# Retimed softmax, scatter and store work in the fused attention and expert kernel: Pool load moved, stores to the output freed of mutual order

A Trainium2 kernel in Tile, reviewed for correctness before it was run.

## The reference

~~~python
import numpy as np
import jax
import jax.numpy as jnp
def _softmax(x, axis=-1):
    return jax.nn.softmax(x, axis=axis)
def _gelu(x):
    return jax.nn.gelu(x, approximate=True)
def _silu(x):
    return jax.nn.silu(x)
def _sigmoid(x):
    return jax.nn.sigmoid(x)
def _layernorm(x, axis=-1, eps=1e-05):
    m = jnp.mean(x, axis=axis, keepdims=True)
    v = jnp.var(x, axis=axis, keepdims=True)
    return (x - m) / jnp.sqrt(v + eps)
def _scatter_add(tgt, idx, src, axis=0):
    return tgt.at[idx].add(src)
def _segment_sum(src, seg, n):
    return jax.ops.segment_sum(src, seg, n)
kernel_name = 'mk_seq_postln_d1_jaxref_r4_a7640d'
def setup_inputs(seed: int=0):
    np.random.seed(seed)
    _w = jnp.asarray
    def _L0_attn_setup():
        import jax, jax.numpy as jnp
        import numpy as np
        B, S, D, H = (2, 512, 512, 16)
        HD = D // H
        key = jax.random.key(seed)
        kx, kq, kk, kv, ko = jax.random.split(key, 5)
        scale = 1.0 / np.sqrt(D)
        return {'x': jax.random.normal(kx, (B, S, D), dtype=jnp.float32), 'wq': jax.random.normal(kq, (D, D), dtype=jnp.float32) * scale, 'wk': jax.random.normal(kk, (D, D), dtype=jnp.float32) * scale, 'wv': jax.random.normal(kv, (D, D), dtype=jnp.float32) * scale, 'wo': jax.random.normal(ko, (D, D), dtype=jnp.float32) * scale}
    _L0_attn_in = _L0_attn_setup()
    def _L0_ffn_setup():
        import jax, jax.numpy as jnp
        import numpy as np
        RANK = 64
        SCALING = 1.0 / RANK
        TEMPERATURE = 1.0
        key = jax.random.key(seed)
        k_x, k_a, k_b, k_w = jax.random.split(key, 4)
        B_, S, D = (4, 512, 512)
        E, R, O = (8, RANK, 512)
        x = jax.random.normal(k_x, (B_, S, D), dtype=jnp.float32)
        A = jax.random.normal(k_a, (E, R, D), dtype=jnp.float32) * (1.0 / np.sqrt(D))
        Bw = jax.random.normal(k_b, (E, O, R), dtype=jnp.float32) * 0.02
        Wr = jax.random.normal(k_w, (E, D), dtype=jnp.float32) * (1.0 / np.sqrt(D))
        br = jnp.zeros((E,), dtype=jnp.float32)
        return {'x': x, 'A': A, 'B': Bw, 'Wr': Wr, 'br': br}
    _L0_ffn_in = _L0_ffn_setup()
    _d = {'L0_attn_x': _L0_attn_in['x'], 'L0_attn_wq': _L0_attn_in['wq'], 'L0_attn_wk': _L0_attn_in['wk'], 'L0_attn_wv': _L0_attn_in['wv'], 'L0_attn_wo': _L0_attn_in['wo'], 'L0_ffn_A': _L0_ffn_in['A'], 'L0_ffn_B': _L0_ffn_in['B'], 'L0_ffn_Wr': _L0_ffn_in['Wr'], 'L0_ffn_br': _L0_ffn_in['br']}
    _x0 = _d['L0_attn_x']
    _d['L0_attn_x'] = jax.random.normal(jax.random.fold_in(jax.random.key(seed), 1), (4, 1024, 512), dtype=_x0.dtype)
    del _x0
    return _d
def reference(L0_attn_x, L0_attn_wq, L0_attn_wk, L0_attn_wv, L0_attn_wo, L0_ffn_A, L0_ffn_B, L0_ffn_Wr, L0_ffn_br):
    def _L0_attn_ref(x, wq, wk, wv, wo):
        import jax, jax.numpy as jnp
        import numpy as np
        B, S, D, H = (2, 512, 512, 16)
        HD = D // H
        bsz, seqlen, dim = x.shape
        xq = (x @ wq.T).reshape(bsz, seqlen, H, HD)
        xk = (x @ wk.T).reshape(bsz, seqlen, H, HD)
        xv = (x @ wv.T).reshape(bsz, seqlen, H, HD)
        scores = jnp.einsum('bqhd,bkhd->bhqk', xq, xk)
        probs = jax.nn.softmax(scores.astype(jnp.float32), axis=-1).astype(xq.dtype)
        out = jnp.einsum('bhqk,bkhd->bqhd', probs, xv).reshape(bsz, seqlen, dim)
        return out @ wo.T
    def _L0_ffn_ref(x, A, B, Wr, br):
        import jax, jax.numpy as jnp
        import numpy as np
        RANK = 64
        SCALING = 1.0 / RANK
        TEMPERATURE = 1.0
        batch, seq, d = x.shape
        E, out_dim = (B.shape[0], B.shape[1])
        x_flat = x.reshape(-1, d)
        logits = (x_flat @ Wr.T + br) / TEMPERATURE
        probs = jax.nn.softmax(logits, axis=-1)
        expert_idx = jnp.argmax(probs, axis=-1)
        expert_weight = jnp.max(probs, axis=-1)
        h = jnp.einsum('nd,erd->ner', x_flat, A)
        y = jnp.einsum('ner,eor->neo', h, B) * SCALING
        sel = jnp.take_along_axis(y, expert_idx[:, None, None], axis=1)[:, 0, :]
        out_flat = sel * expert_weight[:, None]
        return out_flat.reshape(batch, seq, out_dim)
    x = L0_attn_x
    x = _layernorm(x + _L0_attn_ref(x, L0_attn_wq, L0_attn_wk, L0_attn_wv, L0_attn_wo), axis=-1)
    x = _layernorm(x + _L0_ffn_ref(x, L0_ffn_A, L0_ffn_B, L0_ffn_Wr, L0_ffn_br), axis=-1)
    return x
_drawn_inputs = setup_inputs
def setup_inputs(seed=0):
    import zlib
    import numpy as np
    out = dict(_drawn_inputs(seed))
    spreads = {'L0_ffn_br': (0.0, 0.8)}
    factors = {'L0_ffn_A': 8.0, 'L0_ffn_B': 8.0, 'L0_ffn_Wr': 8.0}
    for name, (base, spread) in spreads.items():
        noise = np.random.default_rng([zlib.crc32(name.encode()), seed]).standard_normal(out[name].shape)
        drawn = base * np.exp(spread * noise) if base else spread * noise
        out[name] = jnp.asarray(drawn.astype(out[name].dtype))
    for name, factor in factors.items():
        out[name] = (out[name] * factor).astype(out[name].dtype)
    return out
~~~

## The kernel before

This version passed the check below.

Parts that the change does not touch are left out, as marked.

~~~python
from contextlib import ExitStack
import concourse.bass as bass
import concourse.tile as tile
from concourse import mybir
from concourse.bass import ts
from concourse.masks import make_identity
from concourse._compat import with_exitstack
F32 = mybir.dt.float32
BF16 = mybir.dt.bfloat16
I32 = mybir.dt.int32
U32 = mybir.dt.uint32
AF = mybir.ActivationFunctionType
ALU = mybir.AluOpType
AX = mybir.AxisListType
PSUM = bass.MemoryType.PSUM
P = 128
HD = 32
GH = P // HD
QC = 256
NP = 3
EPS = 1e-5
def keep_order(tc):
    last = {}
    for i in list(tc.nc.cur_bb.bb.instructions):
        if i.engine in last:
            tc.add_manual_dep(
# ... lines 27 to 50 left out
):
    nc = tc.nc
    pe, act, dve, pool, sync = nc.tensor, nc.scalar, nc.vector, nc.gpsimd, nc.sync
    B, S, D = x.shape
    E = wr.shape[1]
    C = D // P
    NK = S // P
    NQ = S // QC
    TQ = QC // P
    NS = 2 * NK
    KP = NK // 2
    HT = NK // 2
    TS = 2 * HT
    H2 = D // 2
    R = rank
    NT = S // P
    NX = 2 * NT
    W = D + 2
    NOWHERE = 1 << 20
    assert P == 2 * R and NX == 2 * E and NT + E - 1 <= NX and NS == NQ * KP == 2 * TS and E * R == D
    scaling = 1.0 / rank
    const = ctx.enter_context(tc.tile_pool(name="const", bufs=1))
    work = ctx.enter_context(tc.tile_pool(name="work", bufs=2))
    dram = ctx.enter_context(tc.tile_pool(name="dram", bufs=1, space=bass.MemoryType.DRAM))
    psum = ctx.enter_context(tc.tile_pool(name="psum", bufs=1, space=PSUM))
    banks = [psum.tile([P, 512], F32, tag=f"bank{i}", name=f"bank{i}") for i in range(8)]
# ... lines 77 to 80 left out
    def weight(name, src, more=0):
        w = const.tile([P, C, src.shape[1] + more], F32, tag=name, name=name)
        rows = src.rearrange("(c p) o -> p c o", p=P)
        return w, lambda eng, cols: eng.dma_start(w[:, :, cols], rows[:, :, cols])
    def load_xt(b, n):
        t = work.tile([P, C, QC], F32, tag="xT", name="xT", bufs=3)
# ... lines 87 to 97 left out
    ident = const.tile([P, P], F32, tag="ident", name="ident")
    make_identity(nc, ident)
    ident_b = const.tile([P, P], BF16, tag="ident_b", name="ident_b")
    pool.tensor_copy(ident_b, ident)
    ones_b = const.tile([P, P], BF16, tag="ones_b", name="ones_b")
    pool.memset(ones_b, 1.0)
    ones = const.tile([P, HD], F32, tag="ones", name="ones")
    pool.memset(ones, 1.0)
    power = const.tile([P, TQ], F32, tag="power", name="power")
    pool.memset(power, -0.5)
    rev = const.tile([P, TQ, E], F32, tag="rev", name="rev")
    for e in range(E):
        pool.memset(rev[:, :, e], float(E - e))
    before_f = work.tile([P, P], F32, tag="hT", name="before_f")
# ... lines 112 to 121 left out
    before = const.tile([P, P], BF16, tag="before", name="before")
    pool.tensor_copy(before, before_f)
    upto = const.tile([P, 2 * E, E], F32, tag="upto", name="upto")
# ... lines 125 to 129 left out
    full = const.tile([P, NT], F32, tag="full", name="full")
    for m in range(NT):
        pool.memset(full[:, m : m + 1], float(P * m))
    order = const.tile([P, NX], F32, tag="order", name="order")
    for j in range(NX):
        pool.memset(order[:, j : j + 1], float(j))
    place_of = const.tile([P, B * NT], I32, tag="place_of", name="place_of")
    pool.iota(place_of, pattern=[[P, B * NT]], base=0, channel_multiplier=1)
    nothing = const.tile([P, W], F32, tag="nothing", name="nothing")
    pool.memset(nothing, 0.0)
    pool.memset(nothing[:, D + 1 :].bitcast(I32), NOWHERE)
    sorted_x = [dram.tile([NX * P, W], F32, tag=f"sorted{b}", name=f"sorted{b}") for b in range(B - 1)]
    spread_m = [const.tile([P, HT, GH, HD], BF16, tag=f"sm{i}", name=f"sm{i}") for i in range(2)]
    spread_from = [const.tile([P, HT, GH, 2], F32, tag=f"sf{i}", name=f"sf{i}") for i in range(2)]
    for t in spread_m + spread_from:
        pool.memset(t, 0.0)
    pick_f = work.tile([P, GH, HD], F32, tag="hT", name="pick_f")
# ... lines 147 to 157 left out
    pick = const.tile([P, GH, HD], BF16, tag="pick", name="pick")
    pool.tensor_copy(pick, pick_f)
    junk = const.tile([P, 2, 512], BF16, tag="junk", name="junk")
    expand_f = work.tile([E, E, R], F32, tag="probs", name="expand_f", bufs=KP)
# ... lines 162 to 171 left out
    expand = const.tile([E, E * R], BF16, tag="expand", name="expand")
# ... lines 173 to 175 left out
    br_sb = const.tile([P, E], F32, tag="br", name="br_sb")
    nc.gpsimd.dma_start(br_sb, br.to_broadcast((P, E)))
    def split(n, parts, name):
        pool.tensor_copy(parts[0], n)
        r = n
        for i in range(1, NP):
            rest = work.tile(list(n.shape), F32, tag=name, name=name, bufs=2)
# ... lines 183 to 186 left out
    U = len(units)
    LAST = U - C
# ... lines 189 to 192 left out
    maxima = [(maxima[s - s % TS + s % 2 * KP + s % TS // 2], s % 2 * KP + s % TS // 2) for s in range(len(maxima))]
    def summed_early(s):
        return s % TS >= KP
    qT, kT, vS, mT, aT, top, sums, room, probs, dens, both = ({} for _ in range(11))
# ... lines 197 to 205 left out
    def load_wt(h):
        half_wt[h] = work.tile([P, C, 2 * P], F32, tag="hT", name="wt")
# ... lines 208 to 223 left out
    def project_q(u, x):
# ... lines 225 to 227 left out
        qT[u, x.n] = work.tile([P, QC], F32, tag="q", name="q", bufs=4 * NQ)
        dve.tensor_copy(qT[u, x.n], ps)
    def project_k(u, x):
        if x.n == 0:
            kT[u] = work.tile([P, S], F32, tag="k", name="k", bufs=5)
# ... lines 233 to 236 left out
    def project_v(h, x, t):
        if x.n == 0 and t == 0:
            vS[x.b, h] = work.tile([P, NK, H2 + E], F32, tag="v", name="v", bufs=3)
        ps = bank()[:, : H2 + (E if h else 0)]
        for c in range(C):
            pe.matmul(ps, x.x[:, c, ts(t, P)], wv_sb[:, c, columns(h)], start=(c == 0), stop=(c == C - 1))
        dve.tensor_copy(vS[x.b, h][:, x.n * TQ + t, : H2 + (E if h else 0)], ps)
    def scores(s):
        (u, t, n), at = maxima[s]
        i, here = divmod(s, TS)
        at //= 2
        if here == 0:
            top[i] = work.tile([P, HT, GH, 2], F32, tag="top", name="top")
            sums[i] = work.tile([P, TQ, GH, 2], F32, tag="sums", name="sums")
        tiles = [bank() for _ in range(GH)]
        q = qT[u, t // TQ]
        for j, ps in enumerate(tiles):
            r = slice(j * HD, (j + 1) * HD)
            pe.matmul(ps, q[r, ts(t % TQ, P)], kT[u][r, ts(n, 512)], start=True, stop=True)
        for j, ps in enumerate(tiles):
            dve.tensor_reduce(top[i][:, at, j, n : n + 1], ps, axis=AX.X, op=ALU.max, negate=True)
        if at >= TQ:
            for j, ps in enumerate(tiles):
                act.activation(
                    junk[:, j % 2, :],
                    ps,
                    AF.Exp,
                    bias=top[i][:, at, j, n : n + 1],
                    accum_out=sums[i][:, at - TQ, j, n : n + 1],
                )
        if here == TS - 1:
            m = spread_from[i % 2]
            less = work.tile([P, TQ, GH, 2], F32, tag="less", name="less")
            dve.tensor_reduce(m[:, :, :, 0], top[i], axis=AX.X, op=ALU.min)
            dve.tensor_sub(less, m[:, TQ:, :, 0:1].to_broadcast((P, TQ, GH, 2)), top[i][:, TQ:])
            act.activation(less, less, AF.Exp)
            room[i] = m, less
    def invert(i):
        m, less = room[i]
        dve.tensor_mul(less, less, sums[i])
        dve.tensor_reduce(m[:, TQ:, :, 1], less, axis=AX.X, op=ALU.add)
        dve.reciprocal(m[:, TQ:, :, 1], m[:, TQ:, :, 1])
        split(m, [spread_m[i % 2][:, :, :, p : 2 * NP : NP] for p in range(NP)], "mrest")
    def turn_m(i):
        ps = bank()
        for t in range(HT):
            pe.matmul(
                ps[:, ts(t, P)],
                spread_m[i % 2][:, t, :, :].rearrange("p j i -> p (j i)"),
                ident_b,
                start=True,
                stop=True,
            )
        mT[i] = work.tile([P, HT * P], BF16, tag="mT", name="mT", bufs=3)
        act.copy(mT[i], ps)
    def weigh(s):
        u, c, kp = weights[s]
        m = mT[s // TS][:, ts(s % TS // KP, QC)]
        tiles = [bank() for _ in range(GH)]
        rows = [slice(j * HD, (j + 1) * HD) for j in range(GH)]
        for j, ps in enumerate(tiles):
            r = slice(j * HD, j * HD + NP)
            pe.matmul(
                ps.rearrange("p (k q) -> p k q", q=QC),
                ones_b[r, :],
                m[r, :].unsqueeze(1).to_broadcast((NP, 2, QC)),
                start=True,
                stop=False,
            )
        for k in range(2):
            for r, ps in zip(rows, tiles):
                pe.matmul(
                    ps[:, ts(k, QC)],
                    kT[u][r, ts(2 * kp + k, P)],
                    qT[u, c][r, :],
                    start=False,
                    stop=(k == 1),
                )
        pr = work.tile([P, 2, GH, QC], F32, tag="probs", name="probs", bufs=KP)
        probs[u, c, kp] = pr
        for j, ps in enumerate(tiles):
            act.activation(pr[:, :, j, :], ps.rearrange("p (k q) -> p k q", q=QC), AF.Exp)
        if not summed_early(s):
            now = [pr[:, k].rearrange("p j q -> p (j q)") for k in range(2)]
            if kp == 0:
                dens[u, c] = work.tile([P, GH * QC], F32, tag="dens", name="dens", bufs=1)
                pool.tensor_add(dens[u, c], now[0], now[1])
            else:
                for w in now:
                    pool.tensor_add(dens[u, c], dens[u, c], w)
    def settle(s):
        u, c, _ = weights[s]
        b, g = units[u]
        ps = bank()[:, :QC]
        for j in range(GH):
            pe.matmul(ps[j * HD : (j + 1) * HD, :], ones, dens[u, c][:, ts(j, QC)], start=True, stop=True)
        dve.reciprocal(ps, ps)
        aT[b, g, c] = work.tile([P, QC], F32, tag="aT", name="aT", bufs=15)
        dve.tensor_mul(aT[b, g, c], ps, both[u, c])
    def combine(s):
        u, c, _ = weights[s]
        b, g = units[u]
        if summed_early(s):
            ps = bank()[:, :QC]
            for j in range(GH):
                pe.matmul(
                    ps[j * HD : (j + 1) * HD, :],
                    pick[:, j, :],
                    mT[s // TS][:, ts(s % TS // KP, QC)],
                    start=True,
                    stop=True,
                )
            inv = work.tile([P, QC], F32, tag="inv", name="inv", bufs=1)
            dve.tensor_copy(inv, ps)
        ps = bank()[:, :QC]
        v = vS[b, g // 2]
        for k in range(NK):
            for j in range(GH):
                col = (g % 2) * P + j * HD
                pe.matmul(
                    ps[j * HD : (j + 1) * HD, :],
                    v[:, k, col : col + HD],
                    probs[u, c, k // 2][:, k % 2, j, :],
                    start=(k == 0),
                    stop=(k == NK - 1),
                )
        if summed_early(s):
            aT[b, g, c] = work.tile([P, QC], F32, tag="aT", name="aT", bufs=15)
            dve.tensor_mul(aT[b, g, c], ps, inv)
        else:
            both[u, c] = work.tile([P, QC], F32, tag="both", name="both", bufs=1)
            act.copy(both[u, c], ps)
    out_rows = out.rearrange("b s d -> (b s) d")
    def finish_stats(mv):
        rs = work.tile([P, 2, TQ], F32, tag="rs", name="rs", bufs=4)
        var = work.tile([P, TQ], F32, tag="var", name="var")
        pool.tensor_scalar_add(var, mv[:, :, 1], EPS)
        pool.tensor_tensor(rs[:, 0], var, power, ALU.pow)
        pool.tensor_tensor(rs[:, 1], mv[:, :, 0], rs[:, 0], ALU.mult)
        return rs
    def stats(mv, i, h):
        st = work.tile([P, 6], F32, tag="st", name="st")
        dve.bn_stats(st, h)
        dve.bn_aggr(mv[:, i, :], st)
        dve.tensor_scalar_mul(mv[:, i, 0:1], mv[:, i, 0:1], -1.0)
    def apply(h, rs, i, eng=pool):
        scale, shift = rs[:, 0, i : i + 1], rs[:, 1, i : i + 1]
        if eng is act:
            act.activation(h, h, AF.Identity, bias=shift, scale=scale)
        else:
            eng.tensor_scalar(h, h, scale, shift, ALU.mult, ALU.add)
    def finish_logits(raw, rs):
        every = (P, TQ, E)
        pool.tensor_tensor(raw, raw, rs[:, 0].unsqueeze(2).to_broadcast(every), ALU.mult)
        pool.tensor_tensor(raw, raw, br_sb.unsqueeze(1).to_broadcast(every), ALU.add)
    def choose(lg, one):
# ... lines 393 to 395 left out
        best = ps[:, 2 * TQ * E : 2 * TQ * E + TQ]
        dve.tensor_reduce(best, lg, axis=AX.X, op=ALU.max)
        dve.tensor_sub(rest, lg, best.unsqueeze(2).to_broadcast(every))
        ex = work.tile([P, TQ, E], F32, tag="ex", name="ex")
        act.activation(ex, rest, AF.Exp)
        dve.scalar_tensor_tensor(pick, rest, 0.0, rev, ALU.is_equal, ALU.mult)
        first = work.tile([P, TQ], F32, tag="first", name="first")
        dve.tensor_reduce(first, pick, axis=AX.X, op=ALU.max)
        dve.tensor_tensor(one, pick, first.unsqueeze(2).to_broadcast(every), ALU.is_equal)
        return ex
    def weigh_choice(ex, gates):
        den = work.tile([P, TQ], F32, tag="den", name="den")
        dve.tensor_reduce(den, ex, axis=AX.X, op=ALU.add)
        dve.reciprocal(den, den)
        for i, g in enumerate(gates):
            dve.tensor_scalar_mul(g, den[:, i : i + 1], scaling)
    def add_projection(b, n, i, half, h, raw):
        ps = bank()[:, : H2 + (E if half else 0)]
        for c in range(C):
            pe.matmul(ps, aT[b, c, n][:, ts(i, P)], wo_sb[:, c, columns(half)], start=(c == 0), stop=(c == C - 1))
        h = h[:, ts(half, H2)]
        dve.tensor_add(h, ps[:, :H2], h)
        if half:
            dve.tensor_add(raw[:, i], ps[:, H2:], vS[b, 1][:, n * TQ + i, H2:])
    class After:
        def __init__(self, b):
            self.b = b
            self.h, self.mv, self.rs, self.raw, self.ex = {}, {}, {}, {}, {}
            self.x, self.xT, self.wa, self.wb, self.u, self.expert = {}, {}, {}, {}, {}, {}
            self.y_rs, self.scatters, self.steps = {}, [], []
        def load(self, n):
            for t in (TQ * n, TQ * n + 1):
                h = self.h[t] = work.tile([P, W], F32, tag="h", name="h", bufs=NT)
                sync.dma_start(h[:, :D], x[self.b, ts(t, P), :])
                col = self.b * NT + t
                pool.tensor_copy(h[:, D + 1 :].bitcast(I32), place_of[:, col : col + 1])
        def project(self, t, half):
            n, i = divmod(t, TQ)
            if half == 1 and i == 0:
                self.raw[n] = work.tile([P, TQ, E], F32, tag="raw", name="raw")
                self.mv[n] = work.tile([P, TQ, 2], F32, tag="mv", name="mv")
            add_projection(self.b, n, i, half, self.h[t], self.raw.get(n))
            if half == 0:
                return
            stats(self.mv[n], i, self.h[t][:, :D])
            if i == TQ - 1:
                self.rs[n] = finish_stats(self.mv[n])
                finish_logits(self.raw[n], self.rs[n])
        def norm(self, n):
            for i in range(TQ):
                apply(self.h[TQ * n + i][:, :D], self.rs[n], i)
        def choose(self, n):
            if n == 0:
                self.one = work.tile([P, NT + 1, E], BF16, tag="one", name="one", bufs=1)
# ... lines 450 to 453 left out
        def count(self):
# ... lines 455 to 465 left out
            at = [(NT + 1) * E]
            def room(n):
                at[0] += n
                return whole[:, at[0] - n : at[0]]
            tiles, place, slot, whose = room(E), room(2 * E), room(NT), room(NX)
            every = (P, NT, E)
            wide = work.tile([P, NX, E], F32, tag="wide", name="wide", bufs=1)
# ... lines 473 to 481 left out
            base = work.tile([P, E], F32, tag="base", name="base")
# ... lines 483 to 486 left out
            self.slot = work.tile([P, NT], U32, tag="slot_i", name="slot_i")
# ... lines 488 to 495 left out
            self.whose = work.tile([P, NX], I32, tag="whose_i", name="whose_i")
            dve.tensor_copy(self.whose, whose)
        def scatter(self, t):
            i = pool.indirect_dma_start(
                out=sorted_x[self.b],
# ... lines 501 to 509 left out
        def load_tokens(self, k):
            for i in range(2):
                self.x[k, i] = work.tile([P, W], F32, tag="h", name="x", bufs=NT)
                load = sync.dma_start(self.x[k, i], sorted_x[self.b][ts(2 * k + i, P), :]).ins
                for other in self.scatters:
                    tc.add_manual_dep(
# ... lines 516 to 520 left out
        def load_up(self, k):
            for i in range(2):
                j = 2 * k + i
                self.expert[j] = sync.value_load(self.whose[0:1, j : j + 1], min_val=0, max_val=E - 1)
                self.wa[k, i] = work.tile([P, C, R], F32, tag="wa", name="wa", bufs=4)
                sync.dma_start(self.wa[k, i], wa[bass.ds(self.expert[j], 1)].rearrange("e p c r -> (e p) c r"))
        def load_down(self, k):
            self.wb[k] = work.tile([P, D], F32, tag="wb", name="wb", bufs=2)
# ... lines 529 to 533 left out
        def turn_tokens(self, k):
            self.xT[k] = work.tile([P, TQ, C, P], F32, tag="hT", name="xsT")
# ... lines 536 to 540 left out
        def up(self, k):
            ps = bank()
            for c in range(C):
                for i in range(2):
                    pe.matmul(
                        ps[ts(i, R), :P], self.wa[k, i][:, c, :], self.xT[k][:, i, c, :], start=(c == 0), stop=(c == C - 1)
                    )
            self.u[k] = work.tile([P, P], F32, tag="u", name="u")
            act.copy(self.u[k], ps[:, :P])
        def down(self, k):
            tiles = [bank() for _ in range(2)]
            for i, ps in enumerate(tiles):
                pe.matmul(ps, self.u[k][ts(i, R), :], self.wb[k][ts(i, R), :], start=True, stop=True)
            for i, ps in enumerate(tiles):
                t = self.x[k, i]
                dve.scalar_tensor_tensor(t[:, :D], ps, t[:, D : D + 1], t[:, :D], ALU.mult, ALU.add)
        def weigh_y(self, k):
            mv = work.tile([P, TQ, 2], F32, tag="y_mv", name="y_mv")
# ... lines 559 to 561 left out
        def norm_y(self, k):
            for i in range(2):
                apply(self.x[k, i][:, :D], self.y_rs[k], i)
        def store(self, k):
            for i in range(2):
                t = self.x[k, i]
                pool.indirect_dma_start(
                    out=out_rows,
                    out_offset=bass.IndirectOffsetOnAxis(ap=t[:, D + 1 :].bitcast(U32), axis=0),
                    in_=t[:, :D],
                    in_offset=None,
                    bounds_check=B * S - 1,
                    oob_is_err=False,
                )
        def step(self, x):
            if 0 <= x - 1 < NT:
                self.up(x - 1)
            if 0 <= x - 2 < NT:
                self.down(x - 2)
            if x < NT:
                self.turn_tokens(x)
    places = {}
    class Last:
# ... lines 585 to 587 left out
        def load(self):
            for i in range(TQ):
                sync.dma_start(self.h[i], x[B - 1, ts(TQ * self.n + i, P), :])
        def add(self, mv, i):
            stats(mv, i, self.h[i])
            if i == TQ - 1:
                self.rs = finish_stats(mv)
        def project(self, i, half):
            if i == 0 and half == 0:
                self.raw = work.tile([P, TQ, E], F32, tag="raw", name="raw")
                self.mv = work.tile([P, TQ, 2], F32, tag="mv", name="mv")
            add_projection(B - 1, self.n, i, half, self.h[i], self.raw)
            if half == 0:
                return
            self.add(self.mv, i)
            if i == TQ - 1:
                finish_logits(self.raw, self.rs)
        def norm(self):
            for i in range(TQ):
                apply(self.h[i], self.rs, i, pool if self.n < NQ - 1 else act)
        def turn(self):
            self.hT = work.tile([P, C, QC], F32, tag="xT", name="lT", bufs=3)
            for i in range(TQ):
                ps = bank()
                for c in range(C):
                    pe.transpose(ps[:, ts(c, P)], self.h[i][:, ts(c, P)], ident)
                act.copy(self.hT[:, :, ts(i, P)], ps.rearrange("p (c q) -> p c q", q=P))
        def choose(self):
            self.one = work.tile([P, TQ, E], BF16, tag="one2", name="one2", bufs=1)
            self.ex = choose(self.raw, self.one)
        def weigh(self):
            self.gate = work.tile([P, TQ], F32, tag="gate", name="gate")
            weigh_choice(self.ex, [self.gate[:, i : i + 1] for i in range(TQ)])
        def turn_one(self):
            ps = bank()
            for i in range(TQ):
                pe.matmul(ps[:E, ts(i, P)], self.one[:, i, :], ident_b, start=True, stop=True)
            self.oT = work.tile([E, QC], BF16, tag="oT", name="oT", bufs=1)
            act.copy(self.oT, ps[:E, :QC])
        def up(self, k):
            if k == 0:
                self.u = work.tile([P, C, QC], F32, tag="xT", name="lu", bufs=3)
# ... lines 630 to 632 left out
            act.copy(self.u[:, k, :], ps)
        def mask(self):
            for k in range(0, C, 2):
                ps = bank()
                for i in range(2):
                    pe.matmul(ps[:, ts(i, QC)], expand[:, ts(k + i, P)], self.oT, start=True, stop=True)
                u = self.u[:, k : k + 2, :]
                dve.tensor_mul(u, ps.rearrange("p (i q) -> p i q", q=QC), u)
        def down(self, i, half):
            ps = bank()[:, :H2]
            for k in range(C):
                pe.matmul(
                    ps, self.u[:, k, ts(i, P)], places["wd"][:, k, ts(half, H2)], start=(k == 0), stop=(k == C - 1)
                )
            h = self.h[i][:, ts(half, H2)]
            dve.scalar_tensor_tensor(h, ps, self.gate[:, i : i + 1], h, ALU.mult, ALU.add)
            if half == 0:
                return
            if i == 0:
                self.mv = work.tile([P, TQ, 2], F32, tag="y_mv", name="y_mv2")
            self.add(self.mv, i)
        def finish(self):
            self.norm()
            for i in range(TQ):
                sync.dma_start(out[B - 1, ts(TQ * self.n + i, P), :], self.h[i])
    N = len(weights) + NS
    COST_S, COST_T, COST_AV = 4 * 512, 512 + 4 * 512, 4 * NK * QC
    HALF = 4 * C * QC
    SHORTEST = 8800
    pieces, loads = [], {}
    base = [0] * (N + 8 * NS)
    small = {i: [] for i in range(len(base))}
    ahead = {i: [] for i in range(len(base))}
    behind = {i: [] for i in range(len(base))}
    early = {i: [] for i in range(len(base))}
    busy = set()
    class Piece:
        def __init__(self, run, cost, first, last, after=(), load=None, then=(), kind=""):
            self.run, self.cost, self.first, self.last, self.kind = run, cost, first, last, kind
            self.after, self.load, self.then, self.step = after, load, then, None
            pieces.append(self)
        def ready(self, i):
            return self.first <= i and all(p.step is not None and p.step + gap <= i for p, gap in self.after)
    def later(i, cost, f, *args, where=small):
        base[i] += cost
        where[i].append(lambda: f(*args))
    def start_of(u):
        return NS * (u + 1)
    for i in range(len(weights)):
        base[i] += COST_S
        base[i + NS] += COST_T
        u, c, kp = weights[i]
        if kp == KP - 1:
            base[i + NS] += COST_AV + (QC + 4 * QC if summed_early(i) else 0)
            busy.add(i + NS)
    later(0, 600, center)
    for h in range(2):
        early[4].append(lambda h=h: load_wt(h))
        later(12 + h, 600, through_wo, h)
    for i in range(len(weights) // TS):
        later(TS * i + TS, 0, invert, i, where=ahead)
        later(TS * i + TS + 2, 512, turn_m, i)
    for u in range(1, LAST):
        for n in range(NQ):
            x_in = Load(units[u][0], n)
            first = max(start_of(u - 4) + KP * (n + 1), 0)
            for f in (project_q, project_k):
                Piece(lambda f=f, u=u, x_in=x_in: f(u, x_in), HALF, first, start_of(u - 1) - 1, load=x_in)
    for gs in ((0, 1), (2,), (3,)):
        for n in range(NQ):
            x_in = Load(B - 1, n)
            for g in gs:
                u = LAST + g
                first = max(start_of(LAST - 3) + KP * (g + 1), start_of(LAST - 4 + g))
                last = start_of(LAST - 1) + KP * (g // 2 * 2) - 1
                for f in (project_q, project_k) if n == 0 else (project_k,):
                    Piece(lambda f=f, u=u, x_in=x_in: f(u, x_in), HALF, first, last, load=x_in, kind="k")
    for n in range(1, NQ):
        for pair in ((0, 1), (2, 3)):
            x_in = Load(B - 1, n)
            first = start_of(LAST - 3 + n) + KP * (pair[1] + 1)
            last = start_of(LAST - 1) + NS * n + KP * pair[0] - 1
            if n == NQ - 1:
                last = min(last, start_of(LAST) + NS + 2)
            for g in pair:
                Piece(lambda g=g, x_in=x_in: project_q(LAST + g, x_in), HALF, first, last, load=x_in)
    for b in range(B):
        for h in range(2):
            for n in range(NQ):
                x_in = Load(b, n)
                first = max(start_of(C * (b - 1)) + 2 * NS * h, 2)
                last = start_of(C * b) + KP - 2 + (2 * NS * h if b < B - 1 else 2 * KP * h)
                for t in range(TQ):
                    run = lambda h=h, x_in=x_in, t=t: project_v(h, x_in, t)
                    Piece(run, HALF, first, last, load=x_in, kind="v")
    rest = [After(b) for b in range(B - 1)]
    for b, r in enumerate(rest):
        end = start_of(C * b + C)
        for i in range(4):
            part = sorted_x[b].rearrange("(i j p) w -> i p j w", p=P, i=4)[i]
            early[start_of(b * C + i) + 6].append(
                lambda part=part: sync.dma_start(part, nothing.unsqueeze(1).to_broadcast((P, NX // 4, W)))
            )
        p = None
        for t in range(NT):
            n, i = divmod(t, TQ)
            for half in range(2):
                then = []
                if i == TQ - 1 and half == 1:
                    then = [(1, 0, r.norm, n), (3, 0, r.choose, n), (4, 0, r.gate, n)]
                    if n == NQ - 1:
                        then += [(4, 600, r.count)]
                        then += [(5 + k // 4, 0, r.scatter, k) for k in range(NT)]
                p = Piece(
                    lambda r=r, t=t, half=half: r.project(t, half),
                    HALF,
                    end - NS + KP * (n // 2 * 2 + 2),
                    end - NS + KP * (n // 2 * 2 + 2) + (6 if n % 2 else 3),
                    after=[(p, 0)] if p else (),
                    load=loads.setdefault((b, n), lambda r=r, n=n: r.load(n)),
                    then=then,
                )
        for k in range(NT + 2):
            p = Piece(
                lambda r=r, k=k: r.step(k),
                3 * 2200,
                end + 12 + 3 * k,
                end + (20 + 4 * k if b < B - 2 else 19 + 3 * k),
                after=[(p, 3 if k else 9)],
                then=[(-1, 0, r.weigh_y, k - 2), (1, 0, r.norm_y, k - 2), (2, 0, r.store, k - 2)] if k >= 2 else [],
            )
            r.steps.append(p)
    last = {}
    def on_last(n, f, *args):
        def run():
            if n not in last:
                last[n] = Last(n)
            getattr(last[n], f)(*args)
        return run
    for n in range(NQ):
        a = start_of(LAST) + NS * n + NS - 1
        p, ups, downs = None, [], []
        for i in range(TQ):
            for half in range(2):
                then = []
                if i == TQ - 1 and half == 1:
                    gap = 1
                    then = [(gap, 0, on_last(n, "norm")), (gap + 1, 2200, on_last(n, "turn"))]
                    then += [(gap + 1, 0, on_last(n, "choose")), (gap + 2, 0, on_last(n, "weigh"))]
                    then += [(gap + 2, 300, on_last(n, "turn_one"))]
                p = Piece(
                    on_last(n, "project", i, half),
                    HALF,
                    a + 1,
                    a + 6 if n < NQ - 1 else a + 2,
                    after=[(p, 0)] if p else (),
                    load=loads.setdefault((B - 1, n), on_last(n, "load")),
                    then=then,
                )
        for k in range(C):
            ups.append(Piece(on_last(n, "up", k), HALF, a + 4, a + 12, after=[(p, gap + 2)]))
        q = Piece(on_last(n, "mask"), 1024, a + 6, a + 14, after=[(p, gap + 3)] + [(o, 1) for o in ups])
        first = a + 7 if n != NQ - 2 else N + 2
        for i in range(TQ):
            for half in range(2):
                done = i == TQ - 1 and half == 1
                then = [(1, 0, on_last(n, "finish"))] if done else []
                Piece(on_last(n, "down", i, half), HALF, first, a + 20, after=[(q, 1)], then=then)
    for i in range(len(base)):
        todo = [p for p in pieces if p.step is None]
        if not todo:
            break
        def levels(of, when, until):
            total, room, seen, j = 0, 0, 0, i
            for p, after in zip(of, of[1:] + [None]):
                total += p.cost
                if after is None or when(after) > when(p):
                    end = min(until(p, after), N)
                    while j < end:
                        if j not in busy:
                            room, seen = room + base[j], seen + 1
                        j += 1
                    if seen:
                        yield end, (total + room) / seen
        first, last_ = sorted(todo, key=lambda p: p.first), sorted(todo, key=lambda p: p.last)
        supply = list(levels(first, lambda p: p.first, lambda p, after: after.first if after else N))
        level = SHORTEST
        for step, l in levels(last_, lambda p: p.last, lambda p, after: p.last + 1):
            level = max(level, min([l] + [most for end, most in supply if end <= step]))
        length = base[i]
        while True:
            able = [p for p in todo if p.step is None and p.ready(i)]
            begun = {p.load for p in pieces if p.step is not None and isinstance(p.load, Load)}
            p = min(able, key=lambda p: (p.last > i, p.load not in begun, p.last), default=None)
            if p is None or (p.last > i and (i in busy or length + p.cost / 2 > level)):
                break
            assert p.last >= i or i >= N, (i, p.last)
            p.step = i
            length += p.cost
            for gap, cost, f, *args in p.then:
                later(i + abs(gap), cost, f, *args, where=ahead if gap < 0 else small)
    fill = {i: [p for p in pieces if p.step == i] for i in range(len(base))}
    spans = {}
    for p in pieces:
        if p.load:
            f, l = spans.get(p.load, (p.step, p.step))
            spans[p.load] = min(f, p.step), max(l, p.step)
    before_this = [-1, -1, -1]
    for load, (f, l) in sorted(spans.items(), key=lambda e: e[1]):
        where = max(f - 3, 0)
        if isinstance(load, Load):
            where = max(where, before_this[-3] + 1)
            assert where <= f
            before_this.append(max(l, before_this[-1]))
        early[where].append(load)
    for r in rest:
        for k in range(NT):
            early[r.steps[k].step - 2].append(lambda r=r, k=k: r.load_tokens(k))
            early[r.steps[k].step].append(lambda r=r, k=k: r.load_up(k))
            early[r.steps[k + 1].step].append(lambda r=r, k=k: r.load_down(k))
    def take(name, pool_, tag, bufs, src=None):
        t = places[name] = pool_.tile([P, C, D], F32, tag=tag, name=name, bufs=bufs)
        if src is not None:
            sync.dma_start(t, src.rearrange("(c p) o -> p c o", p=P))
    last_k, last_v = (1 + max(p.step for p in pieces if p.kind == kind) for kind in "kv")
    early[last_k].append(lambda: take("wu", const, "wk", 1, wu))
    early[last_v].insert(0, lambda: take("h", const, "wv", 1))
    early[start_of(LAST) + 10].append(lambda: take("wd", work, "v", 3, wb.rearrange("e r d -> (e r) d")))
    x_in = [Load(0, n) for n in range(NQ)]
    for n in range(NQ):
        if n < len(first_xt):
            x_in[n].x = first_xt[n]
        else:
            x_in[n]()
        project_q(0, x_in[n])
        project_k(0, x_in[n])
        if n == 0:
            load_wk(act, slice(P, D))
            load_wv(act, slice(0, H2))
            load_wv(act, slice(H2, D))
    for i in range(len(base)):
        for f in early[i]:
            f()
        for f in ahead[i]:
            f()
        if NS <= i < N:
            weigh(i - NS)
        if i < len(maxima):
            scores(i)
        if i in busy:
            if summed_early(i - NS):
                settle(i - NS - KP)
            combine(i - NS)
        for f in small[i]:
            f()
        for p in fill[i]:
            p.run()
# ... lines 890 to 894 left out
):
# ... lines 896 to 899 left out
    E, R, D = A.shape
# ... lines 901 to 916 left out
    for name, a in layouts.items():
        a = np.ascontiguousarray(a)
        arrays[f"in_{name}"] = a
        args.append(nc.dram_tensor(f"in_{name}", a.shape, mybir.dt.from_np(a.dtype), kind="ExternalInput").ap())
    args.append(nc.dram_tensor("out_0", x.shape, F32, kind="ExternalOutput").ap())
# ... lines 922 to 926 left out
~~~

## The change

The change evens out the load of the engines over the kernel's steps. The scatters of normalised tokens move to steps in which Pool adds no softmax denominators, and the expert steps start two steps later to match. The final reductions of the maxima become a separate `gather`. In the last query chunk, part of the denominator sum moves to TensorE and is settled one step after its values. Stores to `out`, which write different rows, are declared independent, and steps with `i % KP == 1` may take more projection work.

~~~diff
--- before.py
+++ after.py
@@ -263,15 +263,15 @@
                     AF.Exp,
                     bias=top[i][:, at, j, n : n + 1],
                     accum_out=sums[i][:, at - TQ, j, n : n + 1],
                 )
-        if here == TS - 1:
-            m = spread_from[i % 2]
-            less = work.tile([P, TQ, GH, 2], F32, tag="less", name="less")
-            dve.tensor_reduce(m[:, :, :, 0], top[i], axis=AX.X, op=ALU.min)
-            dve.tensor_sub(less, m[:, TQ:, :, 0:1].to_broadcast((P, TQ, GH, 2)), top[i][:, TQ:])
-            act.activation(less, less, AF.Exp)
-            room[i] = m, less
+    def gather(i):
+        m = spread_from[i % 2]
+        less = work.tile([P, TQ, GH, 2], F32, tag="less", name="less")
+        dve.tensor_reduce(m[:, :, :, 0], top[i], axis=AX.X, op=ALU.min)
+        dve.tensor_sub(less, m[:, TQ:, :, 0:1].to_broadcast((P, TQ, GH, 2)), top[i][:, TQ:])
+        act.activation(less, less, AF.Exp)
+        room[i] = m, less
     def invert(i):
         m, less = room[i]
         dve.tensor_mul(less, less, sums[i])
         dve.tensor_reduce(m[:, TQ:, :, 1], less, axis=AX.X, op=ALU.add)
@@ -321,16 +321,24 @@
             if kp == 0:
                 dens[u, c] = work.tile([P, GH * QC], F32, tag="dens", name="dens", bufs=1)
                 pool.tensor_add(dens[u, c], now[0], now[1])
             else:
-                for w in now:
+                for w in now[: added(u, c) - 2 * kp]:
                     pool.tensor_add(dens[u, c], dens[u, c], w)
+    def added(u, c):
+        return NK if u < LAST or c < NQ - 1 else NK - 2
     def settle(s):
         u, c, _ = weights[s]
         b, g = units[u]
         ps = bank()[:, :QC]
-        for j in range(GH):
-            pe.matmul(ps[j * HD : (j + 1) * HD, :], ones, dens[u, c][:, ts(j, QC)], start=True, stop=True)
+        others = range(added(u, c), NK)
+        tiles = [probs[u, c, k // 2][:, k % 2] for k in others]
+        tiles.append(dens[u, c].rearrange("p (j q) -> p j q", q=QC))
+        for w in tiles:
+            for j in range(GH):
+                pe.matmul(
+                    ps[j * HD : (j + 1) * HD, :], ones, w[:, j, :], start=(w is tiles[0]), stop=(w is tiles[-1])
+                )
         dve.reciprocal(ps, ps)
         aT[b, g, c] = work.tile([P, QC], F32, tag="aT", name="aT", bufs=15)
         dve.tensor_mul(aT[b, g, c], ps, both[u, c])
     def combine(s):
@@ -346,9 +354,9 @@
                     start=True,
                     stop=True,
                 )
             inv = work.tile([P, QC], F32, tag="inv", name="inv", bufs=1)
-            dve.tensor_copy(inv, ps)
+            act.copy(inv, ps)
         ps = bank()[:, :QC]
         v = vS[b, g // 2]
         for k in range(NK):
             for j in range(GH):
@@ -416,8 +424,13 @@
         h = h[:, ts(half, H2)]
         dve.tensor_add(h, ps[:, :H2], h)
         if half:
             dve.tensor_add(raw[:, i], ps[:, H2:], vS[b, 1][:, n * TQ + i, H2:])
+    stores = []
+    def stored(i):
+        for other in stores:
+            tc.declare_no_dep(i, other, reason="other rows")
+        stores.append(i)
     class After:
         def __init__(self, b):
             self.b = b
             self.h, self.mv, self.rs, self.raw, self.ex = {}, {}, {}, {}, {}
@@ -564,16 +577,17 @@
                 apply(self.x[k, i][:, :D], self.y_rs[k], i)
         def store(self, k):
             for i in range(2):
                 t = self.x[k, i]
-                pool.indirect_dma_start(
+                i = pool.indirect_dma_start(
                     out=out_rows,
                     out_offset=bass.IndirectOffsetOnAxis(ap=t[:, D + 1 :].bitcast(U32), axis=0),
                     in_=t[:, :D],
                     in_offset=None,
                     bounds_check=B * S - 1,
                     oob_is_err=False,
-                )
+                ).ins
+                stored(i)
         def step(self, x):
             if 0 <= x - 1 < NT:
                 self.up(x - 1)
             if 0 <= x - 2 < NT:
@@ -603,9 +617,9 @@
             if i == TQ - 1:
                 finish_logits(self.raw, self.rs)
         def norm(self):
             for i in range(TQ):
-                apply(self.h[i], self.rs, i, pool if self.n < NQ - 1 else act)
+                apply(self.h[i], self.rs, i, pool if self.n < 2 else act)
         def turn(self):
             self.hT = work.tile([P, C, QC], F32, tag="xT", name="lT", bufs=3)
             for i in range(TQ):
                 ps = bank()
@@ -653,13 +667,14 @@
             self.add(self.mv, i)
         def finish(self):
             self.norm()
             for i in range(TQ):
-                sync.dma_start(out[B - 1, ts(TQ * self.n + i, P), :], self.h[i])
+                stored(sync.dma_start(out[B - 1, ts(TQ * self.n + i, P), :], self.h[i]).ins)
     N = len(weights) + NS
     COST_S, COST_T, COST_AV = 4 * 512, 512 + 4 * 512, 4 * NK * QC
     HALF = 4 * C * QC
     SHORTEST = 8800
+    HEAVY = 10900
     pieces, loads = [], {}
     base = [0] * (N + 8 * NS)
     small = {i: [] for i in range(len(base))}
     ahead = {i: [] for i in range(len(base))}
@@ -675,22 +690,36 @@
             return self.first <= i and all(p.step is not None and p.step + gap <= i for p, gap in self.after)
     def later(i, cost, f, *args, where=small):
         base[i] += cost
         where[i].append(lambda: f(*args))
+    def quiet(i, k):
+        for j in range(i, i + 4 * NS):
+            k -= summed_early(j)
+            if k < 0:
+                return j
     def start_of(u):
         return NS * (u + 1)
+    settled_later = set()
     for i in range(len(weights)):
         base[i] += COST_S
         base[i + NS] += COST_T
         u, c, kp = weights[i]
         if kp == KP - 1:
-            base[i + NS] += COST_AV + (QC + 4 * QC if summed_early(i) else 0)
+            base[i + NS] += COST_AV
+            if summed_early(i):
+                base[i + NS] += QC
+            elif added(u, c) == NK:
+                settled_later.add(i + NS)
+                base[i + NS + KP] += 4 * QC
+            else:
+                later(i + NS + 1, 3 * 4 * QC, settle, i)
             busy.add(i + NS)
     later(0, 600, center)
     for h in range(2):
         early[4].append(lambda h=h: load_wt(h))
         later(12 + h, 600, through_wo, h)
     for i in range(len(weights) // TS):
+        later(TS * i + TS - 1, 0, gather, i)
         later(TS * i + TS, 0, invert, i, where=ahead)
         later(TS * i + TS + 2, 512, turn_m, i)
     for u in range(1, LAST):
         for n in range(NQ):
@@ -741,9 +770,9 @@
                 if i == TQ - 1 and half == 1:
                     then = [(1, 0, r.norm, n), (3, 0, r.choose, n), (4, 0, r.gate, n)]
                     if n == NQ - 1:
                         then += [(4, 600, r.count)]
-                        then += [(5 + k // 4, 0, r.scatter, k) for k in range(NT)]
+                        then += [(lambda i, k=k: quiet(i + 5, k // 2), 0, r.scatter, k) for k in range(NT)]
                 p = Piece(
                     lambda r=r, t=t, half=half: r.project(t, half),
                     HALF,
                     end - NS + KP * (n // 2 * 2 + 2),
@@ -755,11 +784,11 @@
         for k in range(NT + 2):
             p = Piece(
                 lambda r=r, k=k: r.step(k),
                 3 * 2200,
-                end + 12 + 3 * k,
-                end + (20 + 4 * k if b < B - 2 else 19 + 3 * k),
-                after=[(p, 3 if k else 9)],
+                end + 14 + 3 * k,
+                end + (22 + 4 * k if b < B - 2 else 21 + 3 * k),
+                after=[(p, 3 if k else 11)],
                 then=[(-1, 0, r.weigh_y, k - 2), (1, 0, r.norm_y, k - 2), (2, 0, r.store, k - 2)] if k >= 2 else [],
             )
             r.steps.append(p)
     last = {}
@@ -775,12 +804,12 @@
         for i in range(TQ):
             for half in range(2):
                 then = []
                 if i == TQ - 1 and half == 1:
-                    gap = 1
-                    then = [(gap, 0, on_last(n, "norm")), (gap + 1, 2200, on_last(n, "turn"))]
-                    then += [(gap + 1, 0, on_last(n, "choose")), (gap + 2, 0, on_last(n, "weigh"))]
-                    then += [(gap + 2, 300, on_last(n, "turn_one"))]
+                    gap = 3 if n < 2 else 2
+                    then = [(1, 0, on_last(n, "norm")), (gap, 2200, on_last(n, "turn"))]
+                    then += [(gap, 0, on_last(n, "choose")), (gap + 1, 0, on_last(n, "weigh"))]
+                    then += [(gap + 1, 300, on_last(n, "turn_one"))]
                 p = Piece(
                     on_last(n, "project", i, half),
                     HALF,
                     a + 1,
@@ -789,10 +818,10 @@
                     load=loads.setdefault((B - 1, n), on_last(n, "load")),
                     then=then,
                 )
         for k in range(C):
-            ups.append(Piece(on_last(n, "up", k), HALF, a + 4, a + 12, after=[(p, gap + 2)]))
-        q = Piece(on_last(n, "mask"), 1024, a + 6, a + 14, after=[(p, gap + 3)] + [(o, 1) for o in ups])
+            ups.append(Piece(on_last(n, "up", k), HALF, a + 4, a + 12, after=[(p, gap + 1)]))
+        q = Piece(on_last(n, "mask"), 1024, a + 6, a + 14, after=[(p, gap + 2)] + [(o, 1) for o in ups])
         first = a + 7 if n != NQ - 2 else N + 2
         for i in range(TQ):
             for half in range(2):
                 done = i == TQ - 1 and half == 1
@@ -818,8 +847,10 @@
         supply = list(levels(first, lambda p: p.first, lambda p, after: after.first if after else N))
         level = SHORTEST
         for step, l in levels(last_, lambda p: p.last, lambda p, after: p.last + 1):
             level = max(level, min([l] + [most for end, most in supply if end <= step]))
+        if i % KP == 1 and i < len(maxima):
+            level = max(level, HEAVY)
         length = base[i]
         while True:
             able = [p for p in todo if p.step is None and p.ready(i)]
             begun = {p.load for p in pieces if p.step is not None and isinstance(p.load, Load)}
@@ -829,9 +860,12 @@
             assert p.last >= i or i >= N, (i, p.last)
             p.step = i
             length += p.cost
             for gap, cost, f, *args in p.then:
-                later(i + abs(gap), cost, f, *args, where=ahead if gap < 0 else small)
+                if callable(gap):
+                    later(gap(i), cost, f, *args)
+                else:
+                    later(i + abs(gap), cost, f, *args, where=ahead if gap < 0 else small)
     fill = {i: [p for p in pieces if p.step == i] for i in range(len(base))}
     spans = {}
     for p in pieces:
         if p.load:
@@ -879,9 +913,9 @@
             weigh(i - NS)
         if i < len(maxima):
             scores(i)
         if i in busy:
-            if summed_early(i - NS):
+            if i - KP in settled_later:
                 settle(i - NS - KP)
             combine(i - NS)
         for f in small[i]:
             f()
~~~

## The check

The check is the build for the chip, then a run in the instruction-level simulator with its race detector on. The run must end, and the outputs must be finite and agree with the reference within bounds. The ways it can end:

A. it passes
B. a data race: two accesses to the same memory (SBUF, PSUM or DRAM) that nothing orders, a PSUM bank conflict among them
C. a semaphore race: a wait that different increments can meet, or an increment or clear that is not ordered with a wait and can change what the wait sees
D. deadlock or hang: instructions wait on each other for ever, whether the build finds the cycle, the simulator stops, or the run times out
E. NaN or inf turns up in an output or on the way
F. wrong values: finite, but they differ from the reference by more than the check allows
G. a read of memory that was never written or still holds another tile's data, or an access out of bounds
H. the build refuses the kernel: no space, an operand or instruction that the hardware rules do not allow, or a check of the builder such as low-precision accumulation
I. the chip stops the program with an error

## The review, before the run

Sizes: NK=8, KP=4, NQ=4, NS=16, TS=8, NT=8, B=4, LAST=12, N=272.

**Checked and found safe**
- `gather(i)` is in `small[8i+7]`, after the last `scores` of the group. `invert(i)` is in `ahead[8i+8]`. `top`, `sums` and `less` have two slots each, which is enough.
- `added`: at kp=3 of the last chunk, `now[: 6 - 6]` is empty. At kp=1 and kp=2 both tiles are added.
- `settle`: for each quadrant, the first matmul has `start` and only the `dens` matmul has `stop`. The kp=3 `probs` tile is read one step after `combine`. Its slot (bufs=KP) is taken again only by the fourth later `weigh`.
- `settled_later` and the `later(i + NS + 1, ...)` branch are exclusive, so each chunk settles once and `aT` keeps its order.
- `act.copy(inv, ps)` is a legal PSUM read, ordered by Tile.
- `stored`: valid rows are distinct, batch B-1 is separate, and padding rows carry `NOWHERE` and fail the bounds check. SBUF reuse is still tracked.
- Last batch: `turn` at `gap`, `up` from `gap + 1` and `mask` from `gap + 2` are in order.

**The place of least trust: scatter against `load_tokens`**

`load_tokens(k)` adds manual dependencies only for scatters already in `self.scatters`, so all eight must have been emitted before it. It runs in `early[r.steps[k].step - 2]`. Scatters run in `small`, which comes after `early` within a step.

Before, scatters ran at p+5 and p+6, where p is the step of the last projection piece. The load came no earlier than p+7, so the order held for every p.

Now scatter k runs at `quiet(p + 5, k // 2)`, the step with that index among those with `j % 8 >= 4`. The load comes no earlier than max(end+12, p+9). With end a multiple of 16 and p in [end, end+6], the last scatter falls as follows:
- p=end: end+12.
- p=end+1: end+13.
- p=end+2: end+14.
- p=end+3 to end+6: end+15.

The earliest permitted load precedes the last scatter in every case. Only a late choice of `steps[0]` could save it.

**Tracing batch 0 (end=80)**
- The work available earlier is used up by step 72. From there the computed level is about 11,100 to 11,200.
- A base of 4608 admits two HALF pieces (4608+4096+2048=10752). A base of 5120 admits one (11264).
- Projection pieces run at 72, 73, 74, 76, 77, then 80, 81, 82, 84 and 85, so p=85.
- `quiet(90, ·)` gives 92, 93, 94 and 95, two scatters each.
- Steps 86 to 94 take u7, u8 and v pieces in complete pairs.
- At step 96, `steps[0]` is ready (first 94, p+11=96) and has the nearest deadline, 102. It fits (4608+3300), so it takes step 96.

`load_tokens(0)` is therefore emitted in `early[94]`, while scatters 4 to 7 follow in `small[94]` and `small[95]`. If a begun pair had pushed `steps[0]` to 97, scatters 6 and 7 would still come after the load.

**What follows**

Tile sees a read followed by writes and makes scatters 4 to 7 wait for the load, so nothing races or deadlocks. The loaded blocks 0 and 1 still hold the `nothing` fill wherever tokens of tiles 4 to 7 belong: zeros and `NOWHERE`. `store` drops those rows.

The zero rows stay finite through the norm because of EPS. The corresponding rows of `out` are never written. Memory never written is NaN in the simulator, so the output is not finite. If the output buffer were preset, this would show as wrong values instead.

Other doubts are small: the `assert where <= f` check on xT loads under the new packing, and the race detector's view of unordered indirect stores. The manual dependency on every scatter suggests the scatters already ran unordered.

Chances: A 9%, B 5%, C 1%, D 4%, E 49%, F 26%, G 4%, H 2%, I 0%.

Forecast: E.

## The result

The version produced NaN or inf.

~~~text
output 0 (4, 1024, 512): relative error nan (under 2e-2 is asked for); farthest at (0, 517, 0): nan for -0.6317002773284912; 78848 of 2097152 elements are not finite
~~~

## The repair

A later version passed the same check. Against the failing version:

~~~diff
--- before.py
+++ after.py
@@ -515,18 +515,19 @@
                 in_=self.h.pop(t),
                 in_offset=None,
                 bounds_check=NX * P - 1,
                 oob_is_err=False,
             ).ins
             for other in self.scatters:
                 tc.declare_no_dep(i, other, reason="other rows")
             self.scatters.append(i)
         def load_tokens(self, k):
+            assert len(self.scatters) == NT
             for i in range(2):
                 self.x[k, i] = work.tile([P, W], F32, tag="h", name="x", bufs=NT)
                 load = sync.dma_start(self.x[k, i], sorted_x[self.b][ts(2 * k + i, P), :]).ins
                 for other in self.scatters:
                     tc.add_manual_dep(
                         load,
                         other.name,
                         mybir.DependencyInfo(mybir.DependencyClass.Sync, mybir.DependencyReason.DATA),
                         reason="any row",
@@ -779,21 +780,21 @@
                     end - NS + KP * (n // 2 * 2 + 2) + (6 if n % 2 else 3),
                     after=[(p, 0)] if p else (),
                     load=loads.setdefault((b, n), lambda r=r, n=n: r.load(n)),
                     then=then,
                 )
         for k in range(NT + 2):
             p = Piece(
                 lambda r=r, k=k: r.step(k),
                 3 * 2200,
-                end + 14 + 3 * k,
-                end + (22 + 4 * k if b < B - 2 else 21 + 3 * k),
-                after=[(p, 3 if k else 11)],
+                end + 17 + 3 * k,
+                end + (25 + 4 * k if b < B - 2 else 21 + 3 * k),
+                after=[(p, 3)] if k else [],
                 then=[(-1, 0, r.weigh_y, k - 2), (1, 0, r.norm_y, k - 2), (2, 0, r.store, k - 2)] if k >= 2 else [],
             )
             r.steps.append(p)
     last = {}
     def on_last(n, f, *args):
         def run():
             if n not in last:
                 last[n] = Last(n)
             getattr(last[n], f)(*args)
@@ -875,19 +876,19 @@
     for load, (f, l) in sorted(spans.items(), key=lambda e: e[1]):
         where = max(f - 3, 0)
         if isinstance(load, Load):
             where = max(where, before_this[-3] + 1)
             assert where <= f
             before_this.append(max(l, before_this[-1]))
         early[where].append(load)
     for r in rest:
         for k in range(NT):
-            early[r.steps[k].step - 2].append(lambda r=r, k=k: r.load_tokens(k))
+            early[r.steps[k].step - 1].append(lambda r=r, k=k: r.load_tokens(k))
             early[r.steps[k].step].append(lambda r=r, k=k: r.load_up(k))
             early[r.steps[k + 1].step].append(lambda r=r, k=k: r.load_down(k))
     def take(name, pool_, tag, bufs, src=None):
         t = places[name] = pool_.tile([P, C, D], F32, tag=tag, name=name, bufs=bufs)
         if src is not None:
             sync.dma_start(t, src.rearrange("(c p) o -> p c o", p=P))
     last_k, last_v = (1 + max(p.step for p in pieces if p.kind == kind) for kind in "kv")
     early[last_k].append(lambda: take("wu", const, "wk", 1, wu))
     early[last_v].insert(0, lambda: take("h", const, "wv", 1))
~~~

## Which parts matter

Each of these was run through the same check:

- only the part of the repair at lines 524 to 524 (from `for i in range(2):`) of the failing version: was refused by the build ("AssertionError:  /   line 958, in kernel: attention_then_experts(tc, *args, R) /   line 910, in attention_then_experts: f()")
- only the part of the repair at lines 788 to 790 (from `end + 14 + 3 * k,`) of the failing version: produced NaN or inf, as before
- only the part of the repair at lines 884 to 884 (from `early[r.steps[k].step - 2].append(lambda r=r, k=k: r.load_tokens(k))`) of the failing version: produced NaN or inf, as before
- the repair without its part at lines 524 to 524 (from `for i in range(2):`) of the failing version: passed the check
- the repair without its part at lines 788 to 790 (from `end + 14 + 3 * k,`) of the failing version: was refused by the build ("AssertionError:  /   line 958, in kernel: attention_then_experts(tc, *args, R) /   line 910, in attention_then_experts: f()")
- the repair without its part at lines 884 to 884 (from `early[r.steps[k].step - 2].append(lambda r=r, k=k: r.load_tokens(k))`) of the failing version: was refused by the build ("AssertionError:  /   line 958, in kernel: attention_then_experts(tc, *args, R) /   line 910, in attention_then_experts: f()")

## Why

**The fault.** The change let the last scatters be emitted after the first load that reads what they write.

They used to run at `5 + k // 4`, which is steps p+5 and p+6, where p is the step of the last projection piece. They now run at `quiet(i + 5, k // 2)`. `load_tokens(k)` is still placed by `early[r.steps[k].step - 2].append(...)`. The first expert step moved by only two, to `end + 14` and `after=[(p, 3 if k else 11)]`.

**The arithmetic.** Take NK=8, KP=4, TS=8, with `end` a multiple of 16. The window of the last projection piece puts p between end and end+6.

- Quiet steps are those with `j % 8 >= 4`.
- The fourth quiet step from p+5, where scatters 6 and 7 run, is end+12, end+13 or end+14 for p = end, end+1 or end+2. For p from end+3 to end+6 it is end+15.
- The load for k=0 may run in `early` of max(end+12, p+9).
- Within a step, `early` runs before `small`, where the scatters are.

So for every p, the earliest permitted load comes before the last scatters. Before the change it came at p+7 or later, after p+6.

**From there to NaN.**
- `load_tokens` adds its manual dependencies only for entries already in `self.scatters`.
- A scatter emitted later is a write after that read, so the load takes the earlier `nothing` fill.
- Such a row carries `NOWHERE`, and `store` drops it through `bounds_check=B * S - 1`.
- The token's row of `out` is then never written, and the simulator fills unwritten memory with NaN.

The tool's count fits: 78848 = 154 × 512, a whole number of rows. Row 517 of batch 0 lies in token tile 4, one of the later scatters.

**The repair.** Two timing parts work together. `end + 17 + 3 * k` puts the first expert step no earlier than end+17. `early[r.steps[k].step - 1]` then puts the load in `early[end+16]` or later, after `small[end+15]`, for every permitted p. This cures the order of emission. Since p+11 never exceeds end+17, dropping the 11-step gap loses nothing.

The runs of parts agree:
- The window alone gave NaN. The load may fall in `early[end+15]`, ahead of scatters in `small[end+15]`.
- The offset alone gave NaN. The load may fall in `early[end+13]`.
- Either timing part with the assert, but without the other, was refused by the build with an AssertionError.
- Both timing parts without the assert passed.

`assert len(self.scatters) == NT` is therefore only a guard. Alone it refuses the build, which shows directly that a load was emitted before all eight scatters had been.

**What the repair leaves in place.** The split `settle`, `added`, `gather`, `act.copy(inv, ps)`, `stored`, the `norm` engines and `HEAVY` all remain in the passing version. Packing decides which p and which first step occur, so `HEAVY` may have shaped how many rows were lost.

**Not settled.** No run shows the actual steps, how many scatters were late in each batch, or how the 154 rows divide among batches.

## On a chip

Yes: by the code, the same program order would let the load read the fill, the store would drop those rows, and their tokens would never reach `out`. What those rows would then hold on a chip is not shown; it need not be NaN, so the error could be finite and quiet.

## The review in hindsight

The review was right in cause and letter. The deciding step was that `load_tokens` "adds manual dependencies only for scatters already in `self.scatters`, so all eight must have been emitted before it". It followed this with a table of the last scatter against the earliest load for every permitted p, and with the path through `NOWHERE` to rows of `out` that are never written.

The table is what holds. The runs of the single timing parts agree with the same arithmetic, and the assert confirms the emission order.

The step-by-step trace of batch 0, with levels "about 11,100 to 11,200" and p=85, is weaker. No run printed those steps, and the review gave no working for the level. Its claim that scatters 4 to 7 came late is borne out by row 517, which lies in tile 4: with this cause scatter 4 followed the load, and scatters 5 to 7 are placed no earlier than scatter 4. Whether scatters 0 to 3 came in time is not shown.

## What to carry to other kernels

When a change moves producers to computed times, bound the latest producer and the earliest consumer over every permitted schedule, and include the order of the lists within one step. A dependency added from a list covers only what the list holds at that moment, so assert that the list is complete; here that assert turned wrong output into a build error. Where padding rows are dropped on purpose, a read that comes too early can lose real rows without a race being reported, as here.
